# A change to a kernel

A Trainium2 kernel in raw Bass. Each change is traced through the code before it is run; then its result is given, and at the end why.

## The inputs

From the reference program:

~~~python
kernel_name = 'mk_macaron_d2_jaxref_r8_fcd4b0'
~~~

The reference program's inputs, by name, type and shape:

~~~text
L0_attn_x: float32 [16, 256, 128]
L0_attn_Wq: float32 [256, 128]
L0_attn_bq: float32 [256]
L0_attn_Wk: float32 [256, 128]
L0_attn_bk: float32 [256]
L0_attn_Wv: float32 [128, 128]
L0_attn_bv: float32 [128]
L0_attn_Wo: float32 [128, 128]
L0_attn_bo: float32 [128]
L0_attn_head_norm_w: float32 [16, 8]
L0_attn_lq1: float32 [16, 8]
L0_attn_lk1: float32 [16, 8]
L0_attn_lq2: float32 [16, 8]
L0_attn_lk2: float32 [16, 8]
L0_ffn_router_w: float32 [8, 128]
L0_ffn_experts_bias: float32 [8]
L0_ffn_w1: float32 [8, 128, 256]
L0_ffn_w3: float32 [8, 128, 256]
L0_ffn_w2: float32 [8, 256, 128]
L0_ffn_sw1: float32 [1, 128, 256]
L0_ffn_sw3: float32 [1, 128, 256]
L0_ffn_sw2: float32 [1, 256, 128]
L1_attn_q_w: float32 [128, 128]
L1_attn_k_w: float32 [128, 128]
L1_attn_v_w: float32 [128, 128]
L1_attn_o_w: float32 [128, 128]
L1_attn_cs_w1: float32 [32, 128]
L1_attn_cs_b1: float32 [32]
L1_attn_cs_w2: float32 [16, 32]
L1_attn_cs_b2: float32 [16]
L1_attn_decay_params: float32 [16, 8]
L1_ffn_ln_gamma: float32 [128]
L1_ffn_ln_beta: float32 [128]
L1_ffn_fc1_q: int32 [128, 512]
L1_ffn_fc1_scales: float32 [1, 512]
L1_ffn_fc1_bias: float32 [512]
L1_ffn_fc2_q: int32 [512, 128]
L1_ffn_fc2_scales: float32 [4, 128]
L1_ffn_fc2_bias: float32 [128]
~~~

## The kernel

This version passes the check below. Parts that the changes do not touch are left out, as marked.

~~~python
from contextlib import ExitStack
import numpy as np
import concourse.bass as bass
from concourse import mybir
F32 = mybir.dt.float32
F32R = mybir.dt.float32r
F16 = mybir.dt.float16
BF16 = mybir.dt.bfloat16
I32 = mybir.dt.int32
ALU = mybir.AluOpType
ACT = mybir.ActivationFunctionType
AX = mybir.AxisListType
P = 128
TG = 4
GN = TG * P
LN_EPS = 1e-5
REGION = 4096 + 256
# ... lines 18 to 23 stand in the diff
        self.nc, self.ctx, self.prefix = nc, ctx, prefix
        self.sems = []
# ... lines 26 to 29 left out
    def sem(self, name):
        sem = self.nc.alloc_semaphore(f"{self.prefix}_{name}")
        self.sems.append(sem)
        return sem
    def sb(self, name, shape, dt):
        return self.ctx.enter_context(self.nc.sbuf_tensor(f"{self.prefix}_{name}", shape, dt))
# ... lines 36 to 44 left out
        self.engine, self.sem, self.per_round = engine, sem, per_round
# ... lines 46 to 57 left out
class ExpertWeights:
    def __init__(self, nc, ctx, w, tiles):
        self.w = w
        D, E = w["router_T"].shape
        NE, H = E + 1, w["w1"].shape[2]
        NC = H // P
        nm = Names(nc, ctx, "exp")
# ... lines 65 to 69 left out
        self.router_lo = nm.sb("router_lo", [P, E], F16)
        self.rbias = nm.sb("rbias", [P, E], F32)
        self.ident_h = nm.sb("ident_h", [P, P], F16)
        self.earlier = nm.sb("earlier", [P, P], F16)
# ... lines 74 to 90 stand in the diff
        sp.dma_start(self.rbias[:], w["router_bias"].broadcast_to([P, E])).then_inc(self.consts_in, 16)
        sp.dma_start(self.before[:], w["earlier"]).then_inc(self.consts_in, 16)
# ... lines 93 to 98 stand in the diff
    NE = E + 1
    H = ew.up_hi.shape[3]
    NC = H // P
    NT = x.shape[1] - TG
    NG = NT // TG
    TB = 2 * TG
    BATCHES = [(0, 1), (1, 2)] + [(g, g + 2) for g in range(2, NG, 2)]
# ... lines 106 to 112 stand in the diff
        return slice(BATCHES[b][0] * TG, BATCHES[b][1] * TG)
    def size_of(b):
# ... lines 115 to 119 left out
    with ExitStack() as ctx:
        nm = Names(nc, ctx, tag)
# ... lines 122 to 124 left out
        stats = nm.sb("stats", [P, NT, 6], F32)
        mv = nm.sb("mv", [P, NT, 2], F32)
        var = nm.sb("var", [P, NT], F32)
# ... lines 128 to 134 stand in the diff
        equal = nm.sb("equal", [P, TB, E], F32)
        count = nm.sb("count", [P, TB, E], F32)
        going = nm.sb("going", [P, TB, E], F32)
        top = nm.sb("top", [P, 2, TB], F32)
        chosen = nm.sb("chosen", [P, 2, NT, E], F32)
# ... lines 140 to 153 stand in the diff
        upto = nm.sb("upto", [P, E], F32)
        all_one = nm.sb("all_one", [P, E], F32)
# ... lines 156 to 161 left out
        end_up = nm.sb("end_up", [P, 1], I32)
        pad_rows = nm.sb("pad_rows", [P, 2], I32)
        passed = nm.sb("passed", [P, SLOTS, E], F32)
        moved = nm.sb("moved", [P, SLOTS, E], F32)
# ... lines 166 to 179 stand in the diff
        o_ps = nm.ps("o_ps", [P, 2, 512], F32)
        r_ps = o_ps[:, 1, 0:NT * E].rearrange("p (t e) -> p t e", e=E)
        c_ps = o_ps[:, 1, NT * E:NT * E + 2 * (TB + 1) * E].rearrange("p (b t e) -> p b t e", b=2, e=E)
# ... lines 183 to 195 left out
        xn_hi = nm.sem("xn_hi")
        xn_lo = nm.sem("xn_lo")
# ... lines 198 to 203 left out
        scattered = nm.sem("scattered")
        gap_ready = nm.sem("gap_ready")
# ... lines 206 to 212 stand in the diff
        gT_in_psum = nm.sem("gT_in_psum")
        gT_ready = nm.sem("gT_ready")
# ... lines 215 to 218 left out
        hi_ready = nm.sem("hi_ready")
        lo_ready = nm.sem("lo_ready")
# ... lines 221 to 227 stand in the diff
        s_u = nm.sem("s_u")
        s_act = nm.sem("s_act")
# ... lines 230 to 236 left out
        def _(sp):
# ... lines 238 to 242 left out
                sp.dma_start(down[:, 0:E], w["w2"].rearrange("e (c p) d -> p e c d", p=P)).then_inc(down_in, 16)
                sp.dma_start(down[:, E], w["sw2"][0].rearrange("(c p) d -> p c d", p=P)).then_inc(down_in, 16)
# ... lines 245 to 270 stand in the diff
                pool.wait_ge(var_ready, g + 1)
                nc.gpsimd.tensor_tensor(rstd[:, g * TG:(g + 1) * TG], var[:, g * TG:(g + 1) * TG], neghalf[:, 0:TG],
                                        ALU.pow).then_inc(rstd_ready, 1)
            def scatter(g):
                batch = next(b for b in range(NB) if BATCHES[b][0] <= g < BATCHES[b][1])
                pool.wait_ge(rows_ready, batch + 1)
                pool.wait_ge(xn_lo, g + 1)
                for t in range(g * TG, (g + 1) * TG):
# ... lines 279 to 301 stand in the diff
                rstd_of(g)
            for g in range(NG):
                if g == NG - 1:
                    pads()
                scatter(g)
# ... lines 307 to 321 stand in the diff
                a.wait_ge(up_in[e], 32)
                nc.scalar.activation(ew.up_hi[:, e], up[:, e], ACT.Copy).then_inc(up_hi_done, 1)
            def normalise(g):
                a.wait_ge(shift_ready, g + 1)
                if g >= 2:
                    a.wait_ge(xn_lo, g - 1)
                for t in range(TG):
                    n = g * TG + t
                    last = nc.scalar.activation(xn[:, g % 2, t], x[:, n], ACT.Identity, bias=shift[:, n:n + 1], scale=rstd[:, n:n + 1])
# ... lines 331 to 337 stand in the diff
            def gate_tanh():
                a.wait_ge(gap_ready, NB)
# ... lines 340 to 347 left out
            def shared_high(g):
                for c in range(NC):
                    n = g * NC + c
                    a.wait_ge(s_h, n + 1)
                    if n >= HR:
                        a.wait_ge(s_done, (n - HR) // NC + 1)
                    nc.scalar.activation(h_hi[:, n % HR], h[:, c], ACT.Copy).then_inc(s_hi, 1)
# ... lines 355 to 377 left out
            for s in range(SLOTS + 3):
# ... lines 379 to 383 left out
                if s >= 3:
# ... lines 385 to 391 stand in the diff
                    if s >= HR:
                        a.wait_ge(y_in_psum, s - HR + 1)
                    nc.scalar.activation(h_hi[:, s % HR], h[:, s % 2], ACT.Copy).then_inc(hi_ready, 1)
            gate_tanh()
        @block.vector
        def _(dve):
            step = Steps(dve, dve_own, 0)
# ... lines 399 to 410 left out
            def shift_of(g):
                dve.wait_ge(rstd_ready, g + 1)
                tiles = slice(g * TG, (g + 1) * TG)
                nc.vector.scalar_tensor_tensor(shift[:, tiles], mv[:, tiles, 0], -1.0, rstd[:, tiles], ALU.mult,
                                               ALU.mult).then_inc(shift_ready, 1)
# ... lines 416 to 422 stand in the diff
                step(nc.vector.tensor_reduce(top[:, k, 0:n], values[:, 0:n], op=ALU.max, axis=AX.X))
                step(nc.vector.tensor_tensor(equal[:, 0:n], values[:, 0:n], top[:, k, 0:n].unsqueeze(2).broadcast_to([P, n, E]), ALU.is_equal))
                step(nc.vector.tensor_tensor_scan(count[:, 0:n].rearrange(flat), going[:, 0:n].rearrange(flat), equal[:, 0:n].rearrange(flat),
                                                  0.0, ALU.mult, ALU.add))
                step(nc.vector.scalar_tensor_tensor(chosen[:, k, tiles], count[:, 0:n], 1.0, equal[:, 0:n], ALU.is_equal, ALU.mult))
            def route(b):
                n, tiles = size_of(b), tiles_of(b)
                dve.wait_ge(logits_in_psum, BATCHES[b][1])
                step(nc.vector.tensor_tensor(logits[:, 0:n], r_ps[:, tiles], ew.rbias[:].unsqueeze(1).broadcast_to([P, n, E]), ALU.add))
                first_of_equals(0, logits, b)
                step(nc.vector.scalar_tensor_tensor(rest[:, 0:n], chosen[:, 0, tiles], LAST, logits[:, 0:n], ALU.mult, ALU.add))
# ... lines 434 to 439 stand in the diff
                step(nc.vector.tensor_tensor(base[:, 0:n], c_ps[:, b % 2, 0:n], run[:].unsqueeze(1).broadcast_to([P, n, E]), ALU.add))
                nc.vector.tensor_tensor(placed[:, :, 0:n], chosen[:, :, tiles], base[:, 0:n].unsqueeze(1).broadcast_to([P, 2, n, E]), ALU.mult)
                step(nc.vector.tensor_tensor(run[:], run[:], c_ps[:, b % 2, n], ALU.add))
                with nc.allow_low_precision(reason="whole numbers below 2**24"):
                    nc.vector.tensor_reduce(rows[:, :, tiles], placed[:, :, 0:n], op=ALU.add, axis=AX.X).then_inc(rows_ready, 1)
            def make_pads():
                step(nc.vector.tensor_tensor(ends[:], run[:], ew.pad_of[:, 0:E], ALU.mult))
                step(nc.vector.tensor_reduce(end[:], ends[:], op=ALU.add, axis=AX.X))
                place, spare = ew.pad_of[:, E:E + 1], ew.pad_of[:, E + 1:E + 2]
# ... lines 449 to 457 left out
            def make_tables():
# ... lines 459 to 466 left out
                step(nc.vector.tensor_tensor_scan(upto[:], all_one[:], slots_of[:], 0.0, ALU.mult, ALU.add))
                step(nc.vector.tensor_tensor(passed[:], slot_no, upto[:].unsqueeze(1).broadcast_to([P, SLOTS, E]), ALU.is_ge))
                with nc.allow_low_precision(reason="whole numbers below 2**24"):
                    nc.vector.tensor_reduce(expert_tab[:], passed[:], op=ALU.add, axis=AX.X)
# ... lines 471 to 484 stand in the diff
                step(nc.vector.tensor_scalar(gate[:, 1, 0:NT], tgap[:], -0.25, 0.25, ALU.mult, ALU.add))
            def split_low(e, n):
                dve.wait_ge(up_hi_done, n + 1)
                nc.vector.tensor_tensor(ew.up_lo[:, e], up[:, e], ew.up_hi[:, e], ALU.subtract).then_inc(up_split, 1)
            def split_down(part):
                dve.wait_ge(down_in, 32)
                step(nc.vector.tensor_copy(ew.down_hi[:, part], down[:, part]))
                nc.vector.tensor_tensor(ew.down_lo[:, part], down[:, part], ew.down_hi[:, part], ALU.subtract).then_inc(down_split, 1)
# ... lines 493 to 500 left out
            def shared_low(g):
                for c in range(NC):
                    n = g * NC + c
                    dve.wait_ge(s_hi, n + 1)
                    if n >= HR:
                        dve.wait_ge(s_done, (n - HR) // NC + 1)
                    nc.vector.tensor_tensor(h_lo[:, n % HR], h[:, c], h_hi[:, n % HR], ALU.subtract).then_inc(s_lo, 1)
            def shared_add(g):
                dve.wait_ge(s_done, g + 1)
                xs = x[:, g * TG:(g + 1) * TG].rearrange("p t d -> p (t d)")
                nc.vector.scalar_tensor_tensor(xs, o_ps[:, 0], 0.5, xs, ALU.mult, ALU.add).then_inc(s_added, 1)
            def keep_gT(s):
                dve.wait_ge(gT_in_psum, s + 1)
# ... lines 514 to 519 stand in the diff
            nc.vector.memset(either[:], 0.0)
            if first_layer:
                nc.vector.memset(ew.ones[:], 1.0)
            statistics(0)
            statistics(1)
# ... lines 525 to 532 stand in the diff
                nc.vector.tensor_tensor(ew.router_lo[:], ew.router[:], ew.router_hi[:], ALU.subtract).then_inc(router_split, 1)
# ... lines 534 to 539 left out
            for g in range(NG + 3):
# ... lines 541 to 561 left out
                if first_layer and g == 1:
# ... lines 563 to 589 stand in the diff
                nc.vector.engine_nop().then_inc(fetch_used, 1)
        @block.tensor
        def _(pe):
            def transpose_x(g):
                pe.wait_ge(xn_lo, g + 1)
                if g >= 2:
                    pe.wait_ge(xT_ready, g - 1)
# ... lines 597 to 603 stand in the diff
                if g >= 1:
# ... lines 605 to 648 left out
            def transpose_rows(s):
                pe.wait_ge(row_in[s % XR], 16 * (s // XR + 1))
                if s >= 2:
                    pe.wait_ge(gT_ready, s - 1)
                for part in range(2):
                    for j in range(J):
                        c0 = part * SLOT + j * P
# ... lines 656 to 674 left out
            def expert_down(s):
                e = experts.pop(s)
                pe.wait_ge(lo_ready, s + 1)
                if s >= 2:
                    pe.wait_ge(y_ready, s - 1)
# ... lines 680 to 688 left out
                last.then_inc(y_in_psum, 1)
            pe.wait_ge(router_split, 1) if first_layer else None
# ... lines 691 to 722 left out
            pe.wait_ge(y_ready, SLOTS)
class LaterWeights:
    def __init__(self, nc, ctx, w):
# ... lines 726 to 728 left out
        nm = Names(nc, ctx, "later")
# ... lines 730 to 741 left out
        D, QKV = w["wqkv"].shape
# ... lines 743 to 755 left out
    def load(self, sp):
        w = self.w
        sp.dma_start(self.wqkv[:], w["wqkv"]).then_inc(self.diff_in, 16)
        sp.dma_start(self.qkv_bias[:], w["qkv_bias"].broadcast_to(self.qkv_bias.shape)).then_inc(self.diff_in, 16)
        sp.dma_start(self.diff_wo[:], w["wo_T"]).then_inc(self.diff_in, 16)
        sp.dma_start(self.wo_bias[:], w["wo_bias"].broadcast_to([P, P])).then_inc(self.diff_in, 16)
# ... lines 762 to 765 left out
        sp.dma_start(self.lam_in[:], w["lam"].unsqueeze(0).broadcast_to(self.lam_in.shape)).then_inc(self.diff_in, 16)
        sp.dma_start(self.q1[:], w["fc1_q"]).then_inc(self.ffn_in, 16)
        sp.dma_start(self.s1[:], w["fc1_scales"].broadcast_to(self.s1.shape)).then_inc(self.ffn_in, 16)
        sp.dma_start(self.q2[:], w["fc2_q"].rearrange("(c p) d -> p c d", p=P)).then_inc(self.ffn_in, 16)
        sp.dma_start(self.s2[:], w["fc2_scales"].unsqueeze(0).broadcast_to(self.s2.shape)).then_inc(self.ffn_in, 16)
        sp.dma_start(self.cols[:], w["ffn1_cols"]).then_inc(self.ffn_in, 16)
        sp.dma_start(self.bias2[:], w["fc2_bias"].broadcast_to([P, P])).then_inc(self.ffn_in, 16)
# ... lines 773 to 776 left out
        sp.dma_start(self.lin_rows[:], w["rows"]).then_inc(self.lin_in, 16)
# ... lines 778 to 783 left out
    nm = Names(nc, ctx, "deq")
# ... lines 785 to 820 left out
def quantized_ffn(nc, tag, x, ident, neghalf, made, w, out_tiles=None, stored=None):
    NC = w["hi1"].shape[1] // P
    NG = x.shape[1] // TG - 1
    with ExitStack() as ctx:
        nm = Names(nc, ctx, tag)
# ... lines 826 to 840 left out
        t_ps = nm.ps("t_ps", [P, GN], F32)
# ... lines 842 to 854 left out
        y_in_psum = nm.sem("y_in_psum")
        y_ready = nm.sem("y_ready")
# ... lines 857 to 862 left out
        def _(sp):
            if out_tiles is None:
                return
            for g in range(NG):
                sp.wait_ge(z_added, g + 1)
                tiles = slice(g * TG, (g + 1) * TG)
                sp.dma_start(out_tiles[:, tiles], x[:, tiles]).then_inc(stored, 16)
            sp.wait_ge(stored, 16 * NG)
        @block.gpsimd
        def _(pool):
# ... lines 873 to 878 left out
            def add_bias(g):
                pool.wait_ge(x_kept, g + 1)
                xs = x[:, g * TG:(g + 1) * TG]
# ... lines 882 to 895 left out
        def _(a):
            def high(g):
                a.wait_ge(hT_in_psum, g + 1)
                if g >= 2:
                    a.wait_ge(y_in_psum, (g - 1) * NC)
                nc.scalar.activation(hT_hi[:, g % 2], t_ps[:], ACT.Copy).then_inc(hT_hi_ready, 1)
            def silu(g, c):
                a.wait_ge(y_in_psum, g * NC + c + 1)
                if c == 0 and g >= 2:
                    a.wait_ge(z_ready, g - 1)
                nc.scalar.activation(y[:, g % 2, c], y_ps[:, c], ACT.Silu, bias=w["bias1"][:, c:c + 1]).then_inc(y_ready, 1)
# ... lines 907 to 923 left out
        def _(dve):
# ... lines 925 to 957 left out
            def low(g):
                dve.wait_ge(hT_hi_ready, g + 1)
                nc.vector.tensor_tensor(hT_lo[:, g % 2], t_ps[:], hT_hi[:, g % 2].bitcast(F32), ALU.subtract).then_inc(hT_ready, 1)
            def add_z(g):
                dve.wait_ge(z_ready, g + 1)
                dve.wait_ge(x_biased, g + 1)
                xs = x[:, g * TG:(g + 1) * TG].rearrange("p t d -> p (t d)")
                nc.vector.scalar_tensor_tensor(xs, z_ps[:, g % 2], 0.25, xs, ALU.mult, ALU.add).then_inc(z_added, 1)
# ... lines 966 to 990 left out
        def _(pe):
# ... lines 992 to 998 left out
            def up(g, c):
                if c == 0:
                    pe.wait_ge(hT_ready, g + 1)
                if g >= 1:
                    pe.wait_ge(y_ready, (g - 1) * NC + c + 1)
# ... lines 1004 to 1006 left out
                last.then_inc(y_in_psum, 1)
            def down(g):
                pe.wait_ge(y_ready, (g + 1) * NC)
# ... lines 1010 to 1025 left out
def diff_attention(nc, tag, x, ident, neghalf, made, later, ew):
# ... lines 1027 to 1030 left out
    NB = (x.shape[1] - TG) // 2
# ... lines 1032 to 1036 left out
    QKV = 3 * MAPS * HD - MAPS * HD // 2
    W2 = QKV // 2
# ... lines 1039 to 1045 stand in the diff
        rope_cos, rope_sin = later.rope_cos, later.rope_sin
        wqkv_hi = nm.sb("wqkv_hi", [P, QKV], F32R)
# ... lines 1048 to 1050 left out
        ident_h = nm.sb("ident_h", [P, P], F16)
# ... lines 1052 to 1059 left out
        xn = nm.sb("xn", [P, 2, P], F32)
# ... lines 1061 to 1089 left out
        if ew:
            yg = nm.sb("yg", [P, 2, 2, P], F32)
        fetched = nm.sem("fetched")
        fetch_added = nm.sem("fetch_added")
# ... lines 1094 to 1134 left out
        y_in_psum = nm.sem("y_in_psum")
# ... lines 1136 to 1142 left out
        def unit(u):
# ... lines 1144 to 1148 left out
        def _(sp):
            sp.wait_ge(packs_ready, 6)
            def turn(A, B, C, D, par):
# ... lines 1152 to 1155 left out
                for half in range(2):
                    wait_apart(sp, packT_ready, A * 4 + (4 if half else 1), made)
                    if C is not None:
                        wait_apart(sp, st_ready, C * STEPS + HALF * (half + 1), made)
# ... lines 1160 to 1165 stand in the diff
        @block.gpsimd
        def _(pool):
# ... lines 1168 to 1176 left out
            nc.gpsimd.memset(v[:], 0.0).then_inc(packs_ready, 1)
            nc.gpsimd.memset(k_one[:, 0].bitcast(F32), 0.0).then_inc(packs_ready, 1)
# ... lines 1179 to 1196 stand in the diff
                        pr = prob[:, u % RING].rearrange("p (m q) -> p m q", m=n)[:, :, 0:P]
                        nc.gpsimd.affine_select(out=pr, in_=pr, compare_op=ALU.is_ge, fill=0.0, base=0,
# ... lines 1199 to 1229 left out
        def _(a):
            a.wait_ge(lam_summed, 1)
            nc.scalar.activation(lam_exp[:], lam_sum[:], ACT.Exp).then_inc(lam_exped, 1)
            def turn(A, B, C, D, par):
                for u in range(STEPS):
                    if D is not None and u == 3:
                        a.wait_ge(pv_done, (D + 1) * PAIRS)
                        a.wait_ge(o_in_psum, D * 2 + 1)
                        nc.scalar.activation(oT[:, 0], ot_ps[:, 0], ACT.Copy).then_inc(oT_copied, 1)
                    if C is not None:
# ... lines 1240 to 1243 left out
                        if u == 1:
                            a.wait_ge(qmT_in_psum, C * 2 + 2)
                            nc.scalar.activation(qmT[:, par, :, 0:P], m16[1].rearrange("p (c q) -> p c q", q=P),
                                                 ACT.Copy).then_inc(qmT_ready, 1)
                        if u == 14:
# ... lines 1249 to 1251 left out
                            nc.scalar.activation(oT[:, 0], ot_ps[:, 0], ACT.Copy).then_inc(oT_copied, 1)
                    if D is not None:
                        if u == 13:
                            a.wait_ge(onT_in_psum, D + 1)
                            nc.scalar.activation(onT[:], m_ps[:, 0, 0:S], ACT.Copy).then_inc(onT_ready, 1)
                    if A is not None:
                        if u == 3:
                            a.wait_ge(xT_in_psum, A + 1)
                            nc.scalar.activation(xT_hi[:], m_ps[:, 0, 0:S], ACT.Copy).then_inc(xT_hi_ready, 1)
                        if u == 14:
# ... lines 1262 to 1266 left out
                            for j in range(2):
                                src = rot[:, j, 0:MAPS].unsqueeze(2).broadcast_to([P, MAPS, 2, HD])
                                dst = q_pack[:, par, j].rearrange("p m (r d) -> p m r d", d=2 * HD)[:, :, :, 0:HD]
                                nc.scalar.activation(dst, src, ACT.Copy).then_inc(pack_hi, 1)
                        if u == 15:
                            if not below(A, 1):
                                a.wait_ge(packT_in_psum, A * 4)
                            for j in range(2):
                                src = rot[:, j, MAPS:].unsqueeze(2).broadcast_to([P, MAPS, 2, HD])
                                dst = k_pack[:, j, :, 0:2 * HD].rearrange("p m (r d) -> p m r d", d=HD)
                                nc.scalar.activation(dst, src, ACT.Copy).then_inc(pack_hi, 1)
                        if u == 19:
# ... lines 1279 to 1282 left out
                            nc.scalar.activation(kT[:, 0:4], m16[0].rearrange("p (c q) -> p c q", q=S),
                                                 ACT.Copy).then_inc(packT_ready, 1)
                        if u in (20, 21):
                            j = u - 20
                            a.wait_ge(packT_in_psum, A * 4 + 2 + j)
                            nc.scalar.activation(qT[:, par, :, j * P:(j + 1) * P], m16[1 - j].rearrange("p (c q) -> p c q", q=P),
                                                 ACT.Copy).then_inc(packT_ready, 1)
                    if B is not None and u == 22:
                        a.wait_ge(qmT_in_psum, B * 2 + 1)
                        nc.scalar.activation(qmT[:, 1 - par, :, P:], m16[1].rearrange("p (c q) -> p c q", q=P),
                                             ACT.Copy).then_inc(qmT_ready, 1)
                    if A is not None and u == 23:
                        a.wait_ge(packT_in_psum, A * 4 + 4)
                        nc.scalar.activation(kT[:, 4:8], m16[0].rearrange("p (c q) -> p c q", q=S),
                                             ACT.Copy).then_inc(packT_ready, 1)
            turns(a, turn)
        @block.vector
        def _(dve):
# ... lines 1301 to 1318 left out
            nc.vector.tensor_reduce(lam_sum[:], lam_in[:, 0:2], op=ALU.add, axis=AX.X).then_inc(lam_summed, 1)
# ... lines 1320 to 1326 left out
            once(nc.vector.tensor_tensor(branch[:, :, 1], lam_exp[:, 1], lam_exp[:, 0], ALU.subtract))
            nc.vector.tensor_scalar(branch[:, :, 1], branch[:, :, 1], -LAMBDA_INIT, None, ALU.add).then_inc(prepared, 1)
            nc.vector.memset(q_pack[:].bitcast(F32), 0.0).then_inc(packs_ready, 1)
# ... lines 1330 to 1341 stand in the diff
                j, m0, n = (1, 2 * u, 2) if u < 16 else (0, 4 * (u - 16), 4)
                nc.vector.tensor_reduce(q_pack[:, par, j, m0:m0 + n, 3 * HD], s_ps[:, u % 2].rearrange("p (m k) -> p m k", m=n),
                                        op=ALU.max, axis=AX.X, negate=True).then_inc(max_ready, 1)
            def weigh(b, half):
# ... lines 1346 to 1352 left out
                nc.vector.tensor_tensor(weighted[:, :, 16 * half:16 * half + 16], om[:, :, :, 0:HD],
                                        inv[:].unsqueeze(3).broadcast_to([P, 2, 16, HD]), ALU.mult).then_inc(o_weighted, 1)
# ... lines 1355 to 1363 left out
            def turn(A, B, C, D, par):
                for u in range(STEPS):
# ... lines 1366 to 1374 left out
                    if ew and A is not None:
                        if u in (9, 14) and 1 <= A < NB - 1:
                            add_fetched(A, (u - 9) // 5)
                        if u == 20 and 1 <= A < NB - 1:
                            dve.wait_ge(fetch_added, A * 4)
                    if A is not None:
# ... lines 1381 to 1388 left out
                        if u == 3:
                            dve.wait_ge(xT_hi_ready, A + 1)
                            nc.vector.tensor_tensor(xT_lo[:], m_ps[:, 0, 0:S], xT_hi[:].bitcast(F32),
                                                    ALU.subtract).then_inc(xT_ready, 1)
# ... lines 1393 to 1422 left out
                    if D is not None:
# ... lines 1424 to 1432 left out
                        if u == 15:
                            dve.wait_ge(y_in_psum, D + 1)
                            xs = x[:, bass.ds(D * 2, 2)]
# ... lines 1436 to 1445 left out
            dve.wait_ge(x_added, 2 * NB)
# ... lines 1447 to 1612 left out
def linear_attention(nc, tag, x, ident, neghalf, made, later):
# ... lines 1614 to 1622 left out
    with ExitStack() as ctx:
        nm = Names(nc, ctx, tag)
        w_in, c_in, wo, cs2, b1, rows = later.lin_w, later.lin_c, later.lin_wo, later.lin_cs2, later.lin_b1, later.lin_rows
# ... lines 1626 to 1638 left out
        xn = nm.sb("xn", [P, TG, P], F32)
# ... lines 1640 to 1678 left out
        y_ready = nm.sem("y_ready")
# ... lines 1680 to 1682 left out
        def pairs(engine, group):
# ... lines 1684 to 1775 left out
        def _(dve):
# ... lines 1777 to 1792 left out
            def low(g, b):
                dve.wait_ge(xT_hi_ready, g + 1)
                nc.vector.tensor_tensor(xT_lo[:, b], tkq_ps[:], xT_hi[:, b].bitcast(F32), ALU.subtract).then_inc(xT_ready, 1)
# ... lines 1796 to 1811 left out
            nc.vector.tensor_scalar(half_b2[:], rows[:, 0:1], 0.5, None, ALU.mult).then_inc(prepared, 1)
# ... lines 1813 to 1820 left out
            def scan(g, b, f):
# ... lines 1822 to 1829 left out
                if not early(g, 1) or f >= STATES:
                    dve.wait_ge(y_ready, n + 1 - STATES)
                nc.vector.tensor_tensor_scan(state[:, f % STATES], lam_ps[:, b], kv[:, f % RING],
                                             0.0, ALU.mult, ALU.add).then_inc(state_ready, 1)
            def add_out(g, b):
                dve.wait_ge(y_used, (g + 1) * NF)
                xs = x[:, bass.ds(g * TG, TG)].rearrange("p t d -> p (t d)")
                nc.vector.tensor_tensor(xs, xs, o_ps[:, b], ALU.add).then_inc(x_added, 1)
# ... lines 1838 to 1859 left out
        def _(pe):
# ... lines 1861 to 1887 left out
            def output(g, b, f):
                pe.wait_ge(y_ready, g * NF + f + 1)
# ... lines 1890 to 1920 left out
def build(nc, phases, x_d, const, ins, out_d):
    T = x_d.shape[0] * x_d.shape[1] // P
    with ExitStack() as ctx:
        nm = Names(nc, ctx, "all")
# ... lines 1925 to 1934 left out
        with nc.Block() as block:
            @block.sync
            def _(sp):
                sp.dma_start(ident[:], const["ident"]).then_inc(experts.consts_in, 16)
                for q in range(4):
                    tiles = slice(q * T // 4, (q + 1) * T // 4)
                    sp.dma_start(x[:, tiles], x_tiles[:, tiles]).then_inc(x_in[q], 16)
                    if q == 0:
                        experts.load_consts(sp)
                if "a" not in phases:
                    sp.wait_ge(experts.consts_in, experts.CONSTS)
# ... lines 1946 to 1949 left out
            def _(dve):
                nc.vector.memset(neghalf[:], -0.5)
                nc.vector.memset(x[:, T:], 0.0).then_inc(made, 1)
# ... lines 1953 to 1967 left out
        else:
            with nc.Block() as block:
                @block.sync
                def _(sp):
                    sp.dma_start(out_tiles, x[:, 0:T]).then_inc(stored, 16)
                    sp.wait_ge(stored, 16)
_NAMES = ['L0_attn_x', 'L0_attn_Wq', 'L0_attn_bq', 'L0_attn_Wk', 'L0_attn_bk', 'L0_attn_Wv', 'L0_attn_bv', 'L0_attn_Wo', 'L0_attn_bo', 'L0_attn_head_norm_w', 'L0_attn_lq1', 'L0_attn_lk1', 'L0_attn_lq2', 'L0_attn_lk2', 'L0_ffn_router_w', 'L0_ffn_experts_bias', 'L0_ffn_w1', 'L0_ffn_w3', 'L0_ffn_w2', 'L0_ffn_sw1', 'L0_ffn_sw3', 'L0_ffn_sw2', 'L1_attn_q_w', 'L1_attn_k_w', 'L1_attn_v_w', 'L1_attn_o_w', 'L1_attn_cs_w1', 'L1_attn_cs_b1', 'L1_attn_cs_w2', 'L1_attn_cs_b2', 'L1_attn_decay_params', 'L1_ffn_ln_gamma', 'L1_ffn_ln_beta', 'L1_ffn_fc1_q', 'L1_ffn_fc1_scales', 'L1_ffn_fc1_bias', 'L1_ffn_fc2_q', 'L1_ffn_fc2_scales', 'L1_ffn_fc2_bias']
def layout(inputs):
# ... lines 1976 to 1979 left out
    d["router_T"] = a["L0_ffn_router_w"].T
    d["router_bias"] = a["L0_ffn_experts_bias"].reshape(1, -1)
    d["earlier"] = np.triu(np.ones((P, P), np.float32), 1)
    E = d["router_T"].shape[1]
# ... lines 1984 to 1991 stand in the diff
    d["wo_bias"] = a["L0_attn_bo"].reshape(1, -1)
    d["head_w"] = a["L0_attn_head_norm_w"].reshape(-1, 1)
    d["lam"] = np.stack([a["L0_attn_lq1"], a["L0_attn_lq2"], a["L0_attn_lk1"], a["L0_attn_lk2"]])
# ... lines 1995 to 2030 left out
~~~

## The check

Each version is built for the chip and then run in the instruction-level simulator with its race detector on. The run must end, and the outputs must be finite and agree with the reference within bounds. A version can fail by a data race, a semaphore race, a deadlock, NaN or inf, wrong values, a read of memory that it has not written, or a refusal by the build. The simulator fills memory that was never written with NaN and refuses most reads of bytes that still belong to an earlier tile. The race detector takes semaphore waits and drains, with what follows from them, as order. Queue order serves between TensorE's matmuls and transposes, except in the row-tile case below; on another engine it does not order a compute instruction's write after an earlier compute instruction's read, whatever the distance. It also counts as data races, when nothing orders them, two engines on one PSUM bank and 32-partition quadrant, reads included; two matmuls from different row tiles of one tiling mode into one bank and quadrant; and two Pool instructions in which different Q7 cores both read or both write the same 16 partitions, the cores being counted from each operand's start partition. A wait on an engine's compute instruction covers its earlier compute instructions. Most reads of SBUF or PSUM bytes last written under another tensor's name are refused, padding included.

## Change 1, to the kernel above

~~~diff
--- before.py
+++ after.py
@@ -18,6 +18,7 @@
 PAD = 16
 SLOT = 256
 SLOTS = 39
+ROW = 2 * P + 4
 LAMBDA_INIT = 0.8 - 0.6
 class Names:
     def __init__(self, nc, ctx, prefix):
@@ -74,17 +75,19 @@
         self.ones = nm.sb("ones", [P, P], F16)
         self.region = nm.sb("region", [P, E], F32)
         self.slot_row = nm.sb("slot_row", [P, SLOTS], F32)
-        self.pad_of = nm.sb("pad_of", [P, E + 2], F32)
-        self.zeros = nm.sb("zeros", [P, PAD * 2 * P], F16)
-        self.y_rows = nm.sb("y_rows", [P, 2, tiles], I32)
+        self.pad_of = nm.sb("pad_of", [P, E + 3], F32)
+        self.zeros = nm.sb("zeros", [P, PAD * ROW], F16)
+        self.pair_row = nm.sb("pair_row", [P, tiles], F32)
         self.gate = nm.sb("gate", [P, 2, tiles], F32)
         self.router = nm.sb("router", [P, E], F32)
         self.before = nm.sb("before", [P, P], F32)
         self.consts_in = nm.sem("consts_in")
         rows = E * REGION + P * PAD + P
-        self.xs = nc.dram_tensor("exp_xs", [rows, 2 * P], F16, kind="Internal").ap()
-        self.ys = nc.dram_tensor("exp_ys", [SLOTS * SLOT, P], F32, kind="Internal").ap()
-    CONSTS = 7 * 16
+        pairs = 2 * P * tiles
+        self.xs = nc.dram_tensor("exp_xs", [rows, ROW], F16, kind="Internal").ap()
+        self.ys = nc.dram_tensor("exp_ys", [pairs + P, P], F32, kind="Internal").ap()
+        self.results = self.ys[0:pairs].rearrange("(n p i) d -> p n i d", p=P, i=2)
+    CONSTS = 8 * 16
     def load_consts(self, sp):
         w, E = self.w, self.region.shape[1]
         sp.dma_start(self.router[:], w["router_T"]).then_inc(self.consts_in, 16)
@@ -93,6 +96,7 @@
         sp.dma_start(self.region[:], w["region"].broadcast_to([P, E])).then_inc(self.consts_in, 16)
         sp.dma_start(self.slot_row[:], w["slot_row"].broadcast_to([P, SLOTS])).then_inc(self.consts_in, 16)
         sp.dma_start(self.pad_of[:], w["pad_of"]).then_inc(self.consts_in, 16)
+        sp.dma_start(self.pair_row[:], w["pair_row"]).then_inc(self.consts_in, 16)
 def sorted_moe(nc, tag, x, ident, neghalf, made, ew, first_layer, fetched_here, x_in=None, later=None):
     w = ew.w
     E = ew.router_hi.shape[1]
@@ -106,7 +110,7 @@
     NB = len(BATCHES)
     J = SLOT // P
     XR, HR, YR = 8, 4, 4
-    HELD = 6
+    YG = 2 if first_layer else 4
     AHEAD = 4
     LAST = -3.0e38
     def tiles_of(b):
@@ -128,7 +132,8 @@
         rstd = nm.sb("rstd", [P, NT], F32)
         shift = nm.sb("shift", [P, NT], F32)
         xn = nm.sb("xn", [P, 2, TG, P], F32)
-        xh = nm.sb("xh", [P, NT, 2, P], F16)
+        xh = nm.sb("xh", [P, NT, ROW], F16)
+        xh_words = xh[:, :, 2 * P:].bitcast(F32)
         xT = nm.sb("xT", [P, NG, 2, GN], F16)
         logits = nm.sb("logits", [P, TB, E], F32)
         rest = nm.sb("rest", [P, TB, E], F32)
@@ -140,14 +145,11 @@
         either = nm.sb("either", [P, NB, TB + 1, E], F16)
         base = nm.sb("base", [P, TB, E], F32)
         placed = nm.sb("placed", [P, 2, TB, E], F32)
-        later_by = nm.sb("later_by", [P, E], F32)
-        shifted = nm.sb("shifted", [P, 2, NT, E], F32)
-        shift_by = nm.sb("shift_by", [P, 2, NT], F32)
         run = nm.sb("run", [P, E], F32)
         rows = nm.sb("rows", [P, 2, NT], I32)
         gap = nm.sb("gap", [P, NT], F32)
         tgap = nm.sb("tgap", [P, NT], F32)
-        y_rows, gate = ew.y_rows, ew.gate
+        gate = ew.gate
         n_of = nm.sb("n_of", [P, E], F32)
         filled = nm.sb("filled", [P, E, NT * P // SLOT], F32)
         slots_of = nm.sb("slots_of", [P, E], F32)
@@ -166,14 +168,16 @@
         slot_at = nm.sb("slot_at", [P, SLOTS], F32)
         row_tab = nm.sb("row_tab", [P, SLOTS], I32)
         expert_tab = nm.sb("expert_tab", [P, SLOTS], I32)
-        xg = nm.sb("xg", [P, XR, J, 2 * P], F16)
+        own_region = nm.sb("own_region", [P, SLOTS], F32)
+        dest = nm.sb("dest", [P, SLOTS, J], I32)
+        xg = nm.sb("xg", [P, XR, J, ROW], F16)
         xgT = nm.sb("xgT", [P, 2, 2, SLOT], F16)
         act = nm.sb("act", [P, 2, 512], F32)
         h = nm.sb("h", [P, 2, 512], F32)
         h_hi = nm.sb("h_hi", [P, HR, 512], F16)
         h_lo = nm.sb("h_lo", [P, HR, 512], F16)
         y_sb = nm.sb("y_sb", [P, YR, J, P], F32)
-        yg = nm.sb("yg", [P, 2, TG, 2, P], F32)
+        yg = nm.sb("yg", [P, YG, TG, 2, P], F32)
         t_ps = nm.ps("t_ps", [P, 2, 2 * GN], F16)
         g_ps = nm.ps("g_ps", [P, 2, 512], F32)
         u_ps = nm.ps("u_ps", [P, 2, 512], F32)
@@ -206,7 +210,7 @@
         tgap_ready = nm.sem("tgap_ready")
         tables_ready = nm.sem("tables_ready")
         pads_ready = nm.sem("pads_ready")
-        y_rows_ready = nm.sem("y_rows_ready")
+        dest_ready = nm.sem("dest_ready")
         zeroed = nm.sem("zeroed")
         spare_in = nm.sem("spare_in")
         row_in = [nm.sem(f"row_in{i}") for i in range(XR)]
@@ -221,7 +225,7 @@
         y_in_psum = nm.sem("y_in_psum")
         y_ready = nm.sem("y_ready")
         y_stored = [nm.sem(f"y_stored{i}") for i in range(YR)]
-        fetched = [nm.sem(f"fetched{i}") for i in range(2)]
+        fetched = [nm.sem(f"fetched{i}") for i in range(YG)]
         x_added = nm.sem("x_added")
         fetch_used = nm.sem("fetch_used")
         s_g = nm.sem("s_g")
@@ -245,26 +249,27 @@
             if later:
                 later.load(sp)
             if first_layer:
-                sp.wait_ge(zeroed, 1)
+                sp.wait_ge(zeroed, 2)
                 spare = ew.xs[E * REGION:E * REGION + P * PAD]
                 sp.dma_start(spare.rearrange("(p r) d -> p (r d)", p=P), ew.zeros[:]).then_inc(spare_in, 16)
             def fetch_rows(s):
                 row = sp.value_load(row_tab[0:1, s:s + 1], min_val=0, max_val=E * REGION + P * PAD - SLOT)
                 if s >= XR:
                     sp.wait_ge(gT_in_psum, s - XR + 1)
+                    sp.wait_ge(dest_ready, s - XR + 1)
                 sp.dma_start(xg[:, s % XR], ew.xs[bass.ds(row, SLOT)].rearrange("(j p) d -> p j d", p=P)).then_inc(row_in[s % XR], 16)
-            def store_rows(s):
-                sp.wait_ge(y_ready, s + 1)
-                sp.dma_start(ew.ys[s * SLOT:(s + 1) * SLOT].rearrange("(j p) d -> p j d", p=P), y_sb[:, s % YR]).then_inc(y_stored[s % YR], 16)
             sp.wait_ge(scattered, (2 * NT + 2) * 16)
             if first_layer:
                 sp.wait_ge(spare_in, 16)
             sp.wait_ge(tables_ready, 1)
-            for s in range(SLOTS + HELD):
-                if s < SLOTS:
-                    fetch_rows(s)
-                if s >= HELD:
-                    store_rows(s - HELD)
+            for s in range(SLOTS):
+                fetch_rows(s)
+            for i in range(YR):
+                sp.wait_ge(y_stored[i], 16 * J * len(range(i, SLOTS, YR)))
+            for k in range(fetched_here):
+                if k >= YG:
+                    sp.wait_ge(fetch_used, k - YG + 1)
+                sp.dma_start(yg[:, k % YG], ew.results[:, k * TG:(k + 1) * TG]).then_inc(fetched[k % YG], 16)
         @block.gpsimd
         def _(pool):
             def rstd_of(g):
@@ -279,23 +284,21 @@
                     for k in range(2):
                         nc.gpsimd.indirect_dma_start(
                             out=ew.xs, out_offset=bass.IndirectOffsetOnAxis(ap=rows[:, k, t:t + 1], axis=0),
-                            in_=xh[:, t].rearrange("p a d -> p (a d)"), in_offset=None).then_inc(scattered, 16)
+                            in_=xh[:, t], in_offset=None).then_inc(scattered, 16)
             def pads():
                 pool.wait_ge(pads_ready, 1)
                 for k, unit in enumerate((PAD, 1)):
                     nc.gpsimd.indirect_dma_start(
                         out=ew.xs.rearrange("(n r) d -> n (r d)", r=unit),
                         out_offset=bass.IndirectOffsetOnAxis(ap=pad_rows[:, k:k + 1], axis=0),
-                        in_=ew.zeros[:, 0:unit * 2 * P], in_offset=None).then_inc(scattered, 16)
-            def fetch(k):
-                if k >= 2:
-                    pool.wait_ge(fetch_used, k - 1)
-                for t in range(TG):
-                    for i in range(2):
-                        nc.gpsimd.indirect_dma_start(
-                            out=yg[:, k % 2, t, i], out_offset=None, in_=ew.ys,
-                            in_offset=bass.IndirectOffsetOnAxis(ap=y_rows[:, i, k * TG + t:k * TG + t + 1], axis=0),
-                        ).then_inc(fetched[k % 2], 16)
+                        in_=ew.zeros[:, 0:unit * ROW], in_offset=None).then_inc(scattered, 16)
+            def send(s):
+                pool.wait_ge(dest_ready, s + 1)
+                pool.wait_ge(y_ready, s + 1)
+                for j in range(J):
+                    nc.gpsimd.indirect_dma_start(
+                        out=ew.ys, out_offset=bass.IndirectOffsetOnAxis(ap=dest[:, s, j:j + 1], axis=0),
+                        in_=y_sb[:, s % YR, j], in_offset=None).then_inc(y_stored[s % YR], 16)
             if first_layer:
                 nc.gpsimd.memset(ew.zeros[:].bitcast(F32), 0.0).then_inc(zeroed, 1)
             for g in range(AHEAD):
@@ -307,15 +310,7 @@
                 for n in ahead_at(g):
                     rstd_of(n)
             for s in range(SLOTS):
-                pool.wait_ge(hi_ready, s + 1)
-                if s >= HR:
-                    pool.wait_ge(y_in_psum, s - HR + 1)
-                nc.gpsimd.tensor_tensor(h_lo[:, s % HR], h[:, s % 2], h_hi[:, s % HR], ALU.subtract).then_inc(lo_ready, 1)
-            for i in range(YR):
-                pool.wait_ge(y_stored[i], 16 * len(range(i, SLOTS, YR)))
-            pool.wait_ge(y_rows_ready, 1)
-            for k in range(fetched_here):
-                fetch(k)
+                send(s)
         @block.scalar
         def _(a):
             def split_high(e):
@@ -331,7 +326,7 @@
                 last.then_inc(xn_ready, 1)
             def high(g):
                 a.wait_ge(xn_ready, g + 1)
-                nc.scalar.activation(xh[:, g * TG:(g + 1) * TG, 0], xn[:, g % 2], ACT.Copy).then_inc(xn_hi, 1)
+                nc.scalar.activation(xh[:, g * TG:(g + 1) * TG, 0:P], xn[:, g % 2], ACT.Copy).then_inc(xn_hi, 1)
             def keep_xT(g):
                 a.wait_ge(xT_in_psum, g + 1)
                 nc.scalar.activation(xT[:, g].rearrange("p a n -> p (a n)"), t_ps[:, g % 2], ACT.Copy).then_inc(xT_ready, 1)
@@ -385,7 +380,7 @@
                     n = s - 3
                     a.wait_ge(y_in_psum, n + 1)
                     if n >= YR:
-                        a.wait_ge(y_stored[n % YR], 16 * (n // YR))
+                        a.wait_ge(y_stored[n % YR], 16 * J * (n // YR))
                     nc.scalar.activation(y_sb[:, n % YR].rearrange("p j d -> p (j d)"), o_ps[:, n % 2, 0:J * P], ACT.Copy).then_inc(y_ready, 1)
                 if s < SLOTS:
                     a.wait_ge(h_ready, s + 1)
@@ -416,7 +411,7 @@
             def low(g):
                 dve.wait_ge(xn_hi, g + 1)
                 tiles = slice(g * TG, (g + 1) * TG)
-                nc.vector.tensor_tensor(xh[:, tiles, 1], xn[:, g % 2], xh[:, tiles, 0], ALU.subtract).then_inc(xn_lo, 1)
+                nc.vector.tensor_tensor(xh[:, tiles, P:2 * P], xn[:, g % 2], xh[:, tiles, 0:P], ALU.subtract).then_inc(xn_lo, 1)
             def first_of_equals(k, values, b):
                 n, tiles = size_of(b), tiles_of(b)
                 flat = "p t e -> p (t e)"
@@ -434,6 +429,8 @@
                 first_of_equals(1, rest, b)
                 nc.vector.tensor_tensor(either[:, b, 0:n], chosen[:, 0, tiles], chosen[:, 1, tiles], ALU.add).then_inc(either_ready, 1)
                 nc.vector.tensor_tensor(gap[:, tiles], top[:, 0, 0:n], top[:, 1, 0:n], ALU.subtract).then_inc(gap_ready, 1)
+                step(nc.vector.tensor_tensor(rest[:, 0:n], chosen[:, 0, tiles], ew.region[:].unsqueeze(1).broadcast_to([P, n, E]), ALU.mult))
+                nc.vector.tensor_reduce(xh_words[:, tiles, 0], rest[:, 0:n], op=ALU.add, axis=AX.X)
             def place_rows(b):
                 n, tiles = size_of(b), tiles_of(b)
                 dve.wait_ge(ranks_in_psum, b + 1)
@@ -471,14 +468,8 @@
                 step(nc.vector.tensor_tensor(moved[:], passed[:], jump[:].unsqueeze(1).broadcast_to([P, SLOTS, E]), ALU.mult))
                 step(nc.vector.tensor_reduce(slot_at[:], moved[:], op=ALU.add, axis=AX.X))
                 step(nc.vector.tensor_tensor(slot_at[:], slot_at[:], ew.slot_row[:], ALU.add))
+                step(nc.vector.tensor_scalar(own_region[:], expert_tab[:], float(REGION), None, ALU.mult))
                 nc.vector.tensor_copy(row_tab[:], slot_at[:]).then_inc(tables_ready, 1)
-            def make_y_rows():
-                step(nc.vector.tensor_tensor(later_by[:], upto[:], slots_of[:], ALU.subtract))
-                step(nc.vector.tensor_tensor(later_by[:], later_by[:], ew.region[:], ALU.subtract))
-                step(nc.vector.tensor_tensor(shifted[:].rearrange("p k t e -> p (k t) e"), chosen[:].rearrange("p k t e -> p (k t) e"),
-                                             later_by[:].unsqueeze(1).broadcast_to([P, 2 * NT, E]), ALU.mult))
-                step(nc.vector.tensor_reduce(shift_by[:], shifted[:], op=ALU.add, axis=AX.X))
-                nc.vector.tensor_tensor(y_rows[:, :, 0:NT], rows[:], shift_by[:], ALU.add).then_inc(y_rows_ready, 1)
             def gates():
                 dve.wait_ge(tgap_ready, 1)
                 nc.vector.tensor_scalar(gate[:, 0, 0:NT], tgap[:], 0.25, 0.25, ALU.mult, ALU.add)
@@ -514,6 +505,15 @@
                 if s >= 2:
                     dve.wait_ge(u_ready, s - 1)
                 nc.vector.tensor_copy(xgT[:, s % 2].rearrange("p a n -> p (a n)"), t_ps[:, s % 2, 0:2 * SLOT]).then_inc(gT_ready, 1)
+            def address(s):
+                words = xg[:, s % XR, :, 2 * P:].bitcast(F32)
+                nc.vector.scalar_tensor_tensor(dest[:, s], words[:, :, 0], own_region[:, s:s + 1], words[:, :, 1],
+                                               ALU.not_equal, ALU.add).then_inc(dest_ready, 1)
+            def slot_low(s):
+                dve.wait_ge(hi_ready, s + 1)
+                if s >= HR:
+                    dve.wait_ge(y_in_psum, s - HR + 1)
+                nc.vector.tensor_tensor(h_lo[:, s % HR], h[:, s % 2], h_hi[:, s % HR], ALU.subtract).then_inc(lo_ready, 1)
             nc.vector.memset(going[:, :, 1:], 1.0)
             nc.vector.memset(going[:, :, 0], 0.0)
             nc.vector.memset(all_one[:], 1.0)
@@ -525,8 +525,13 @@
             if first_layer:
                 dve.wait_ge(ew.consts_in, ew.CONSTS)
             nc.vector.tensor_copy(run[:], ew.region[:])
+            nc.vector.tensor_copy(xh_words[:, :, 1], ew.pair_row[:])
             shift_of(0)
             if first_layer:
+                dve.wait_ge(zeroed, 1)
+                pad_words = ew.zeros[:].bitcast(F32).rearrange("p (r w) -> p r w", w=ROW // 2)
+                nc.vector.memset(pad_words[:, :, P:P + 1], -1.0)
+                nc.vector.tensor_copy(pad_words[:, :, P + 1], ew.pad_of[:, E + 2:E + 3].broadcast_to([P, PAD])).then_inc(zeroed, 1)
                 nc.vector.tensor_copy(ew.earlier[:], ew.before[:])
                 nc.vector.tensor_copy(ew.ident_h[:], ident[:])
                 step(nc.vector.tensor_copy(ew.router_hi[:], ew.router[:]))
@@ -563,27 +568,29 @@
                     split_down(slice(E, NE))
                 if first_layer and g == NG:
                     split_down(slice(0, E))
-            make_y_rows()
             keep_gT(0)
+            address(0)
             for s in range(SLOTS):
                 if s + 1 < SLOTS:
                     keep_gT(s + 1)
+                    address(s + 1)
+                if s >= 1:
+                    slot_low(s - 1)
                 dve.wait_ge(act_ready, s + 1)
                 dve.wait_ge(u_ready, s + 1)
-                if s >= 2:
-                    dve.wait_ge(lo_ready, s - 1)
                 nc.vector.tensor_tensor(h[:, s % 2], act[:, s % 2], u_ps[:, s % 2], ALU.mult).then_inc(h_ready, 1)
+            slot_low(SLOTS - 1)
             gates()
             n_added = 0
             dve.wait_ge(s_added, NG)
             for k in range(fetched_here):
-                dve.wait_ge(fetched[k % 2], 16 * 2 * TG * (k // 2 + 1))
+                dve.wait_ge(fetched[k % YG], 16 * (k // YG + 1))
                 for i in range(2):
                     if i:
                         dve.wait_ge(x_added, n_added)
                     for t in range(TG):
                         n = k * TG + t
-                        last = nc.vector.scalar_tensor_tensor(x[:, n], yg[:, k % 2, t, i], gate[:, i, n:n + 1], x[:, n], ALU.mult, ALU.add)
+                        last = nc.vector.scalar_tensor_tensor(x[:, n], yg[:, k % YG, t, i], gate[:, i, n:n + 1], x[:, n], ALU.mult, ALU.add)
                         last.then_inc(x_added, 1)
                         n_added += 1
                 dve.wait_ge(x_added, n_added)
@@ -597,7 +604,7 @@
                 for part in range(2):
                     for t in range(TG):
                         c0 = part * GN + t * P
-                        last = nc.tensor.transpose(t_ps[:, g % 2, c0:c0 + P], xh[:, g * TG + t, part], ew.ident_h[:])
+                        last = nc.tensor.transpose(t_ps[:, g % 2, c0:c0 + P], xh[:, g * TG + t, part * P:(part + 1) * P], ew.ident_h[:])
                 last.then_inc(xT_in_psum, 1)
             def router_product(g):
                 pe.wait_ge(xT_ready, g + 1)
@@ -1039,7 +1046,6 @@
     SCALE = HD ** -0.5
     PACK = 32
     RMS_EPS = 1e-6
-    FETCH_AT = (17, 19, 21, 23)
     with ExitStack() as ctx:
         nm = Names(nc, ctx, tag)
         qkv_bias, wo_bias, head_w, lam_in = later.qkv_bias, later.wo_bias, later.head_w, later.lam_in
@@ -1160,6 +1166,10 @@
                     for r in range(4):
                         rows, ch = slice(32 * r, 32 * r + 32), slice(4 * half, 4 * half + 4)
                         sp.dma_start(k_one[rows, par, r, ch], kT[rows, ch]).then_inc(k_one_ready[half], 16)
+                if ew and A + 2 < NB:
+                    if A >= 1:
+                        sp.wait_ge(fetch_added, A * 4)
+                    sp.dma_start(yg[:], ew.results[:, 2 * A + 4:2 * A + 6]).then_inc(fetched, 16)
             turns(sp, turn)
             for half in range(2):
                 sp.wait_ge(k_one_ready[half], NB * 64)
@@ -1179,18 +1189,8 @@
             pool.wait_ge(packs_ready, 4)
             nc.gpsimd.memset(v[:, :, :, :, HD:HD + 1].rearrange("p a b c d -> p (a b c) d"), 1.0).then_inc(packs_ready, 1)
             nc.gpsimd.memset(k_pack[:, :, :, 3 * HD:3 * HD + 1].rearrange("p a b c -> p (a b) c"), 1.0).then_inc(packs_ready, 1)
-            def fetch(A, n):
-                if n == 0 and A >= 1:
-                    pool.wait_ge(fetch_added, A * 4)
-                i, t = divmod(n, 2)
-                tile = 2 * A + 4 + t
-                nc.gpsimd.indirect_dma_start(
-                    out=yg[:, i, t], out_offset=None, in_=ew.ys,
-                    in_offset=bass.IndirectOffsetOnAxis(ap=ew.y_rows[:, i, tile:tile + 1], axis=0)).then_inc(fetched, 16)
             def turn(A, B, C, D, par):
                 for u in range(STEPS):
-                    if ew and A is not None and A + 2 < NB and u in FETCH_AT:
-                        fetch(A, FETCH_AT.index(u))
                     if C is not None:
                         key, m0, n = unit(u)
                         wait_apart(pool, exp_ready, C * STEPS + u + 1, made)
@@ -1330,12 +1330,12 @@
             nc.vector.memset(k_pack[:].bitcast(F32), 0.0).then_inc(packs_ready, 1)
             def add_fetched(A, i):
                 if i == 0:
-                    dve.wait_ge(fetched, A * 64)
+                    dve.wait_ge(fetched, A * 16)
                 else:
                     dve.wait_ge(fetch_added, A * 4 - 2)
                 for t in range(2):
                     n = A * 2 + 2 + t
-                    nc.vector.scalar_tensor_tensor(x[:, n], yg[:, i, t], ew.gate[:, i, n:n + 1], x[:, n],
+                    nc.vector.scalar_tensor_tensor(x[:, n], yg[:, t, i], ew.gate[:, i, n:n + 1], x[:, n],
                                                    ALU.mult, ALU.add).then_inc(fetch_added, 1)
             def maxima(B, u, par):
                 dve.wait_ge(s_ready, B * STEPS + u + 1)
@@ -1984,8 +1984,10 @@
     d["region"] = (np.arange(E, dtype=np.float32) * REGION).reshape(1, -1)
     d["slot_row"] = (np.arange(SLOTS, dtype=np.float32) * SLOT).reshape(1, -1)
     p = np.arange(P)
+    T = d["x"].shape[0] * d["x"].shape[1]
     d["pad_of"] = np.concatenate([p[:, None] // PAD == np.arange(E), p[:, None] % PAD,
-                                  E * REGION + P * PAD + p[:, None]], axis=1).astype(np.float32)
+                                  E * REGION + P * PAD + p[:, None], 2 * T - 1 + p[:, None]], axis=1).astype(np.float32)
+    d["pair_row"] = (2 * np.arange(T, dtype=np.float32)).reshape(-1, P).T
     d["wqkv"] = np.concatenate([a["L0_attn_Wq"], a["L0_attn_Wk"], a["L0_attn_Wv"]], axis=0).T
     d["qkv_bias"] = np.concatenate([a["L0_attn_bq"], a["L0_attn_bk"], a["L0_attn_bv"]]).reshape(1, -1)
     d["wo_T"] = a["L0_attn_Wo"].T
~~~

### Trace

1. Hunks in order.
- ROW = 260 fp16, so rows of xs, xh, xg and zeros gain two fp32 words.
- y_rows goes and pair_row comes. ys becomes [pairs + 128, 128] with a `results` view, and CONSTS is 8*16.
- HELD goes; YG is 2 or 4. later_by, shifted and shift_by go; own_region and dest come.
- y_rows_ready becomes dest_ready; fetched has YG entries.
- SP: waits zeroed 2, no longer stores slots, ends with plain fetches into yg.
- Pool: `send` scatters results; h_lo and the gather leave.
- ACT: slices of xh; y_stored counted by 16*J.
- DVE: words of xh and zeros, own_region, address, slot_low, no lo_ready wait.
- PE: a slice only. Attention: the fetch moves from Pool to SP. Layout: a pad_of column and pair_row.

2. Constants. Loads on consts_in are ident, router, rbias, before, region, slot_row, pad_of and pair_row: eight, so 128 = CONSTS. DVE waits `ew.CONSTS` before copying pair_row. The tiles argument of ExpertWeights is in left-out lines; the layout's `2 * T - 1 + p` agrees with pairs = 2*P*tiles when tiles = T/P = NT.

3. Geometry. A row is 520 bytes and the words start at byte 512, so both are 4-byte aligned. In zeros as fp32, w = 130 and words 128 and 129 are `P` and `P + 1`. E*REGION + P*PAD + P divides by 16, so the 16-row view stays legal, and `ew.zeros[:, 0:unit * ROW]` matches 4160 or 260 elements.

4. Who writes the words of xh before scatter? Word 1 is copied once near the start, and word 0 by the tensor_reduce at the end of route(b). Pool waits `rows_ready, batch + 1`, raised by a later DVE instruction in place_rows(b), which covers both writes. ACT's `0:P` and DVE's `P:2 * P` are other bytes, and so is what PE reads.

5. Is rest reused safely? route rewrites it after first_of_equals(1), whose instructions end in step. The product itself is a step before the reduce reads it. The next write of rest, in route(b+1), follows the logits step, which covers the reduce. Region values are at most 30464 and one-hot, so the sum is exact, with an fp32 output.

6. Pad words. Pool's memset raises zeroed to 1; DVE waits 1, writes -1.0 and 2T-1+p, and raises it to 2; SP waits 2. DVE's increment cannot come before its own wait, so the count is unambiguous. Pool's pads() waits pads_ready, a later DVE increment. The second call finds zeros already filled.

7. Address values. expert_tab is reduced before the `moved` step, which covers it, and own_region is a step. A first choice gives not_equal = 0 and row 2n; a second choice gives row 2n+1. A pad gives 1 + 2T-1+p = 2T+p, at most 2T+127, inside ys. Every row 0..2T-1 gets one writer, and `results` reads only those.

8. Words of xg. address(s) follows keep_gT(s), which waits gT_in_psum s+1; PE waited row_in for the slot before its transposes. Slot 8 is refetched only after gT_in_psum 1 and dest_ready 1. The operands are SBUF at partition 0 in one quadrant, and the int32 output converts exact whole numbers.

9. The removed wait: is h overwritten while slot_low still reads it? Take s = 2: h[:,0] was read by slot_low(0) in trip 1, before h(1). In trip 2, slot_low(1) waits `hi_ready, 2`. ACT's hi(1) waited h_ready 2, raised by DVE's h(1), which covers slot_low(0). The same chain holds at s = 20 and s = 38. The h_hi and h_lo rings still wait y_in_psum.

10. Can the move deadlock? DVE trip s needs gT_in_psum s+2, then hi_ready s from ACT's trip s-1, then act and u of s. ACT's trip s takes y(s-3), which needs lo of slot s-3, given in DVE trip s-2. PE's main order is left out; no printed line shows a circle.

11. Sends. Each slot adds 32 to y_stored[s%4]; ACT waits 32*(n//4) before rewriting y_sb, for example 32 for n = 4. Slots s and s+4 are thereby ordered. At the end SP waits 16*2*len(range(i,39,4)): 320 for i = 0..2 and 288 for i = 3. Only then does it read results.

12. Do two sends write one row of ys? Real rows are unique. Discard rows are not: a partition p of zeros supplies a 16-row pad block and possibly a one-row pad, all naming 2T+p. By the visible `place` column (p % 16), an expert ending at offset 50 of its last slot could have one-row pad 4 in j = 0 and block 4 from offset 128, in j = 1. Both DMAs would write row 2T+16e+4, with no wait between them. The Trainium skill's DMA page says two DMAs on one queue are not ordered, and that a row repeated within one scatter keeps one writer's data. The pad formula is in left-out lines, and nobody reads those rows, so values are unharmed; a race report on data-dependent DRAM rows remains the open risk.

13. Final fetches. yg[:, k%YG] is [P,4,2,128], as is the results slice. SP waits fetch_used k-YG+1, and DVE waits 16*(k//YG+1). One DMA is in flight per semaphore.

14. Attention. SP's turn(A) fetches tiles 2A+4 and 2A+5 after fetch_added 4A; DVE's add_fetched(A+1) waits 16*(A+1) and adds tiles 2A+4 and 2A+5. yg is [t, i] on both sides. At A = 0 there is no earlier reader. The body above already uses A without a visible guard, so an early return for None must lie in the left-out lines.

15. Space. The first call shrinks a little, since shifted alone frees 2 KiB. The second gains 8 KiB through YG = 4, whose total cannot be formed here.

16. Weighing. Values, counts and buffer reuse close. The riskiest new reuse, h without lo_ready, is closed by `dve.wait_ge(hi_ready, s + 1)`. The likeliest failure is a DRAM write race on the discard rows (B), possible rather than shown, since the pad formula is unseen. The forecast is a pass, with limited confidence.

Verdict before the run: it passes the check (chance of passing: 60 in 100).

### Result

The version produced NaN or inf.

~~~text
NonfiniteError: exp_zeros has 48 nonfinite elements, 0.009014423076923078%
~~~

## Trying a fix

The message names exp_zeros; its percentage makes 48 out of 532480 elements, which is 128 * 4160, so the tensor is judged as fp16. The change copies `2 * T - 1 + p` into fp32 word `P + 1` of 16 rows per partition. If 2T is 8192, which is likely, 8223, 8255 and 8287 (p = 32, 64, 96) have low halves 0x7C00, 0xFC00 and 0x7C00: fp16 infinities. Three partitions times 16 rows give 48. The fp16 DMAs out of `ew.zeros` read them. A repair through the numbers needs exact whole numbers whose fp32 halves are finite fp16. An even number below 16384 has mantissa bit 10 clear, so its low half never has exponent 31. The even `pair_row` values, the multiples of 4352 and -1.0 are already safe. Changing the discard numbers spares every tensor view.

~~~diff
--- before.py
+++ after.py
@@ -86,5 +86,5 @@
         pairs = 2 * P * tiles
         self.xs = nc.dram_tensor("exp_xs", [rows, ROW], F16, kind="Internal").ap()
-        self.ys = nc.dram_tensor("exp_ys", [pairs + P, P], F32, kind="Internal").ap()
+        self.ys = nc.dram_tensor("exp_ys", [pairs + 2 * P, P], F32, kind="Internal").ap()
         self.results = self.ys[0:pairs].rearrange("(n p i) d -> p n i d", p=P, i=2)
     CONSTS = 8 * 16
@@ -1987,5 +1987,5 @@
     T = d["x"].shape[0] * d["x"].shape[1]
     d["pad_of"] = np.concatenate([p[:, None] // PAD == np.arange(E), p[:, None] % PAD,
-                                  E * REGION + P * PAD + p[:, None], 2 * T - 1 + p[:, None]], axis=1).astype(np.float32)
+                                  E * REGION + P * PAD + p[:, None], 2 * T + 2 * p[:, None]], axis=1).astype(np.float32)
     d["pair_row"] = (2 * np.arange(T, dtype=np.float32)).reshape(-1, P).T
     d["wqkv"] = np.concatenate([a["L0_attn_Wq"], a["L0_attn_Wk"], a["L0_attn_Wv"]], axis=0).T
~~~

Pad words become 2T to 2T+254, all even, so no half is an fp16 infinity or NaN. `ALU.not_equal` adds 1, giving discard rows 2T+1 to 2T+255, inside the enlarged `exp_ys` and outside `results`. Only DRAM grows, by 128 rows. The first run may have stopped before the sends, so a race on repeated discard rows, an SBUF total or another ordering fault could still show. Those open points weigh against an otherwise closed fault. Chance of passing: 77 in 100.

The patched version failed with a data race.

~~~text
RaceCondition: Single-core race (core 0)
WRITE(exp_ys) without proper synchronization with prior op WRITE(exp_ys) that updates moe0_y_stored2 to 272, but this WRITE only waited on moe0_y_stored2 >= 256. Both are SDMA packets (numbered per (queue, engine) ring, over the whole run, in the order their producers registered them): prior is packet #134 on SWDGE queue 0 (qPoolDynamic) engine 15; current is packets on SWDGE queue 0 (qPoolDynamic) engines 0,1,2,3 (#135 on engine 0): one is a single packet on engine 15 and the other is sprayed over several engines, of which that one is not known to move, alone, the bytes both touch, so no ring [cut]
[cut]
~~~

### A second try, on top of the first

The infinities are gone; a fault they hid shows. It is the risk of step 12. The prior write raises `moe0_y_stored2` to 272 = 16 * 2 * 8 + 16, so it is slot 34, j = 0. The current write has only the 256 of slots 2 to 30, which ACT awaited before filling slot 34; so it is a later scatter, likely of pads naming the same discard row of exp_ys. `send` issues both with no wait between, and packets on different engines have no ring order. Copies of one `ew.zeros` partition carry one discard number, now as before, so the change's scatter set this off. A repair must order every scatter after the previous one. Waiting on the previous completion within a slot and from slot to slot covers any pad placement; changing the stride of numbers would not.

~~~diff
--- before.py
+++ after.py
@@ -296,5 +296,9 @@
                 pool.wait_ge(dest_ready, s + 1)
                 pool.wait_ge(y_ready, s + 1)
+                if s >= 1:
+                    pool.wait_ge(y_stored[(s - 1) % YR], 16 * J * ((s - 1) // YR + 1))
                 for j in range(J):
+                    if j >= 1:
+                        pool.wait_ge(y_stored[s % YR], 16 * (J * (s // YR) + j))
                     nc.gpsimd.indirect_dma_start(
                         out=ew.ys, out_offset=bass.IndirectOffsetOnAxis(ap=dest[:, s, j:j + 1], axis=0),
~~~

For slot 34, j = 1 now waits for 272, and slot 35 waits for 288 on `y_stored[2]`. Each scatter follows the full completion of the one before, so two scatters cannot race. Pool waits only for sends already issued, so no circle arises, and the totals SP and ACT await are unchanged. Repeated discard rows inside one DMA remain, but earlier slots with pads passed the detector. A later fault in the attention fetches is the main remaining risk. Chance of passing: 77 in 100.

The patched version passed the check.

The run confirms both patches together; the version was not run on a chip. The waits in `send` order even scatters with disjoint rows, giving up the overlap of sends. "A repair must order every scatter" is false: in `address`, a discard row per slot place would also do. Where the pads fall was a guess at left-out lines, and so was the claim that earlier slots with pads had passed the detector. Repeated discard rows within one scatter remain; the run shows only that they were not reported.

## Why change 1 failed

Two rules decide. The first, from the message, is that under this check what a DMA reads as F16 must be finite fp16 values, whatever type its words were written as. Before the change `ew.zeros` held only 0.0. Here the new numbers only satisfy the check: the fp32 bits were right, DVE reads them through `bitcast(F32)`, PE reads only the first 2P columns (its reads of `xg` are in left-out lines that the change does not touch and that were written for rows of 2P), and the Trainium skill's DMA page calls the default operation a memcpy. A chip would likely be unharmed by these patterns; not run.

The second is that two DMAs writing the same bytes need an order between them, such as a completion wait gives: within one ring a later write is not ordered after an earlier write, and nothing is ordered across engines. Before the change `store_rows` gave each slot its own rows of `ys`, so stores in flight together were disjoint. The change took the target from the row's own words, and pad rows share theirs. Since `results` leaves those rows out, the race could not alter the output.

The trace in hindsight. Step 6 is where the first fault was missed. It took `nc.vector.tensor_copy(pad_words[:, :, P + 1], ...)` and checked only the order of the writes and the count of `zeroed`; step 3 checked alignment, and step 7 treated the number as an address. None asked what its bits mean under the declared type, `nm.sb("zeros", [P, PAD * ROW], F16)`. Writing the number of partition 32 in hex, 8192 + 31 as 0x46007C00 if 2T is 8192, would have shown it. Step 16 is therefore false where it says that values close.

Step 12 found the second fault, and step 16 rightly feared it, but the forecast was still a pass. The run reported it once the infinities were gone. Step 12 also rightly says that the 16 rows of a pad block name one row, so a block lying within one half of a slot sends 16 rows of one scatter to a single discard row. The patched version still does that; nothing reads those rows.

To carry over. When fp32 words are packed into a buffer that is checked as fp16, work out both halves of every value they can take: an integer's low mantissa bits can spell an fp16 infinity or NaN. And give rows that nobody reads the same care as the others: two scatters that share one still need a row each, or a wait or an explicit drain between them.
